# A change to a kernel

A Trainium2 kernel in raw Bass. Each change is traced through the code before it is run; then its result is given, and at the end why.

## The inputs

From the reference program:

~~~python
kernel_name = 'mk_cond_resid_d2_seqx_r4_5b225a'
~~~

The reference program's inputs, by name, type and shape:

~~~text
x: float32 [2, 1024, 256]
cond_1024: float32 [2, 256]
L0_cond_base_layer: float32 [256, 256]
L0_cond_w1: float32 [256, 256]
L0_cond_b1: float32 [256]
L0_cond_w2: float32 [256, 4096]
L0_cond_b2: float32 [4096]
L0_cond_ln_g: float32 [256]
L0_cond_ln_b: float32 [256]
L1_cond_Wx: float32 [256, 256]
L1_cond_Wh: float32 [256, 256]
L1_cond_b: float32 [256]
~~~

## The kernel

This version passes the check below. Parts that the changes do not touch are left out, as marked.

~~~python
from contextlib import ExitStack
import numpy as np
import concourse.bass as bass
from concourse import mybir
F32, F16 = mybir.dt.float32, mybir.dt.float16
ACT, ALU = mybir.ActivationFunctionType, mybir.AluOpType
P = 128
NB = 2
T = 1024
D = 256
NM = D // P
RANK = 8
COLS = NM * NB
BLOCK = 32
HALF = BLOCK // 2
NBLOCK = T // BLOCK
SCALE = 256.0
LN_EPS = 1e-5
A, B = 0, 1
def cond_recurrence(nc, x, cond, base, w1, b1, w2, b2, ln_g, ln_b, wx, wh, b, out):
    ctx = ExitStack()
    with ctx:
        def sb(name, shape, dt=F32):
            return ctx.enter_context(nc.sbuf_tensor(name, shape, dt))
        def pb(name, shape, dt=F32):
            return ctx.enter_context(nc.psum_tensor(name, shape, dt))
        def sem(name):
            return ctx.enter_context(nc.semaphore(name))
        ident = sb("ident", [P, P])
        ident16 = sb("ident16", [P, P], F16)
        wh_f = sb("wh_f", [P, NM, D])
        wx_f = sb("wx_f", [P, NM, D])
# ... lines 33 to 35 left out
        wh_s = sb("wh_s", [P, 2, NM, D], F16)
        wx_s = sb("wx_s", [P, 2, NM, D], F16)
        base_s = sb("base_s", [P, 2, NM, D], F16)
        lay_s = sb("lay_s", [P, 2, NB, NM, D], F16)
# ... lines 40 to 44 left out
        cond_r = sb("cond_r", [NB, D])
        cond_n = sb("cond_n", [NB, D])
        cond_c = sb("cond_c", [P, COLS])
        stats = sb("stats", [NB, 6])
        mv = sb("mv", [NB, 2])
        veps = sb("veps", [NB, 1])
        rstd = sb("rstd", [NB, 2])
        warm = sb("warm", [NB, 1])
        vec_r = sb("vec_r", [3 * NM, P])
        vec_c = sb("vec_c", [P, 3, NM])
        ae = sb("ae", [P, NM, NB])
# ... lines 56 to 63 stand in the diff
        xa_s = sb("xa_s", [NB * 4 * RANK, 2, NB, BLOCK], F16)
        x_in = sb("x_in", [P, P])
        x_f = sb("x_f", [P, BLOCK, NM, NB])
        x_s = sb("x_s", [P, 2, NM, NB, BLOCK], F16)
        y_new = sb("y_new", [P, BLOCK, NM, NB])
        y_cur = sb("y_cur", [P, BLOCK, NM, NB])
        y_s = sb("y_s", [P, 2, BLOCK, NM, NB], F16)
        h_f = sb("h_f", [P, BLOCK, COLS])
        h_pre = sb("h_pre", [P, 2, NM, NB], F16)
        h_rnd = sb("h_rnd", [P, 2, NM, NB], F16)
        h_lo = sb("h_lo", [P, 2, NM, NB], F16)
        o_sum = sb("o_sum", [P, HALF * COLS])
        o_row = sb("o_row", [HALF * COLS, P])
        acc = [pb(f"acc{par}", [P, 512]) for par in range(2)]
        pre = [pb(f"pre{half}", [P, NM, 512]) for half in range(2)]
        p_w = pb("p_w", [P, 512])
        p_f = pb("p_f", [P, 512])
        s_cond, s_vec, s_w1, s_b2, s_base = sem("s_cond"), sem("s_vec"), sem("s_w1"), sem("s_b2"), sem("s_base")
        s_w2 = [sem(f"s_w2_{n}") for n in range(4 * NM)]
        s_wh, s_wx, s_b, s_bw = sem("s_wh"), sem("s_wx"), sem("s_b"), sem("s_bw")
        s_ident = sem("s_ident")
        s_ones = sem("s_ones")
        s_hi = sem("s_hi")
        s_split = sem("s_split")
# ... lines 88 to 95 left out
        s_hmm = sem("s_hmm")
        s_hid = sem("s_hid")
        s_hidhi = sem("s_hidhi")
        s_w2hi = sem("s_w2hi")
        s_w2lo = sem("s_w2lo")
        s_abcol = sem("s_abcol")
        s_abst = sem("s_abst")
        s_abt = sem("s_abt")
        s_abts = sem("s_abts")
        s_lmm = sem("s_lmm")
        s_basehi = sem("s_basehi")
        s_baselo = sem("s_baselo")
        s_xa = sem("s_xa")
        s_xahi = sem("s_xahi")
        s_xas = sem("s_xas")
        s_layhi = sem("s_layhi")
        s_layer = sem("s_layer")
        s_link = sem("s_link")
        s_sum = [sem("s_sumA"), sem("s_sumB")]
        s_presum = [sem("s_presumA"), sem("s_presumB")]
        s_hpre = [sem("s_hpreA"), sem("s_hpreB")]
        s_hrnd = [sem("s_hrndA"), sem("s_hrndB")]
        s_hf = [sem("s_hfA"), sem("s_hfB")]
# ... lines 119 to 124 stand in the diff
        s_xturn = sem("s_xturn")
        s_xsplit = sem("s_xsplit")
        s_ymm = sem("s_ymm")
        s_ysplit = sem("s_ysplit")
        s_osum = sem("s_osum")
        s_oturn = sem("s_oturn")
        s_orow = sem("s_orow")
        s_store = sem("s_store")
        s_ofree = sem("s_ofree")
        s_own = sem("s_own")
        W2_PIECES = [(q, k) for q in range(4) for k in range(NM)]
        def tile_of_ab(q):
            return slice(q * P * RANK, (q + 1) * P * RANK)
        x_rows = x.rearrange("b t (m p) -> t m b p", p=P)
        out_rows = out.rearrange("b t (m p) -> t m b p", p=P)
        cols = lambda ap: ap.rearrange("p t m b -> p (t m b)")
        def take(eng, s, n):
            eng.wait_ge(s, n)
            eng.sem_clear(s)
        PARTS = [(0, 0), (1, 0), (0, 1), (1, 1)]
        LAYER = [(bb, mo, ki, pw, px) for bb in range(NB) for mo in range(NM) for ki in range(NM) for pw, px in PARTS]
        PRODUCTS = [(mo, None, 0, 0) for mo in range(NM)] + [(mo, ki, pw, py) for mo in range(NM) for ki in range(NM)
# ... lines 147 to 152 stand in the diff
            return slice(at, at + COLS)
        block = ctx.enter_context(nc.Block())
        @block.sync
        def _(sync):
            def load_w2(n):
                q, k = W2_PIECES[n]
# ... lines 159 to 171 stand in the diff
            sync.wait_ge(s_xfree, 1)
            sync.dma_start(x_in[:, :], x_rows[BLOCK:2 * BLOCK]).then_inc(s_xload, 16)
            sync.sem_inc(s_ofree, 1)
            def store(q, t0, more=True):
                sync.wait_ge(s_orow, q + 1)
                sync.dma_start(out_rows[t0], o_row[:, :]).then_inc(s_store, 16)
                sync.wait_ge(s_store, (q + 1) * 16)
                if more:
                    sync.sem_inc(s_ofree, 1)
            with sync.Fori(0, NBLOCK - 2) as i:
                sync.wait_ge(s_xfree, i + 2)
                sync.dma_start(x_in[:, :], x_rows[bass.ds((i + 2) * BLOCK, BLOCK)]).then_inc(s_xload, 16)
                for half in range(2):
                    store(i * 2 + half, bass.ds(i * BLOCK + half * HALF, HALF))
            for q in range(2 * (NBLOCK - 2), 2 * NBLOCK):
                store(q, slice(q * HALF, (q + 1) * HALF), more=q < 2 * NBLOCK - 1)
        @block.gpsimd
        def _(pool):
            nc.gpsimd.memset(ident[:, :], 0.0).then_inc(s_ident, 1)
# ... lines 191 to 203 stand in the diff
            pool.wait_ge(s_b, 16)
            step(1, nc.gpsimd.tensor_scalar(b_row[:, :], b_row[:, :], SCALE, None, ALU.mult))
            step(2, nc.gpsimd.tensor_copy(b_parts[:, 0, :], b_row[:, :]))
            step(3, nc.gpsimd.tensor_sub(b_rest[:, :], b_row[:, :], b_parts[:, 0, :]))
            step(4, nc.gpsimd.tensor_copy(b_parts[:, 1, :], b_rest[:, :]))
            step(5, nc.gpsimd.tensor_sub(b_parts[:, 2, :], b_rest[:, :], b_parts[:, 1, :]))
            pool.wait_ge(s_ones, 2)
# ... lines 211 to 221 stand in the diff
                for bb, mo, ki, pw, px in todo:
                    last = nc.tensor.matmul(py[:, mo, bb, :], lay_s[:, pw, bb, ki, mo * P:(mo + 1) * P],
                                            x_s[:, px, ki, bb, :], start=(bb, mo, ki, pw, px) == LAYER[0],
                                            stop=True, skip_group_check=True)
                return last
            def input_products(half, todo):
                t = slice(half * HALF, (half + 1) * HALF)
                for mo, ki, pw, py in todo:
                    dst = pre[half][:, mo, 0:HALF * NB]
                    out_channels = slice(mo * P, (mo + 1) * P)
                    if ki is None:
                        last = nc.tensor.matmul(dst, b_w[:, out_channels], ones[:, :], start=True, stop=True,
                                                skip_group_check=True)
                    else:
                        last = nc.tensor.matmul(dst, wx_s[:, pw, ki, out_channels], y_s[:, py, t, ki, :],
                                                start=False, stop=True, skip_group_check=True)
# ... lines 238 to 243 stand in the diff
            def chain_step(half, u, last=False):
                par = u % 2
                full = acc[par][:, z_cols(half, u)].rearrange("p (m b) -> p m b", b=NB)
                def onto(dst, pw, mo, ki, h):
                    return nc.tensor.matmul(dst, wh_s[:, pw, ki, mo * P:(mo + 1) * P], h[:, par, ki, :],
                                            start=False, stop=True, skip_group_check=True)
                for ki in range(NM):
                    pe.wait_ge(s_hpre[half], NM * u + ki + 1)
                    for mo in range(NM):
                        for pw in range(2):
                            onto(full[:, mo, :], pw, mo, ki, h_pre)
                if not last:
                    pe.wait_ge(s_hrnd[half], u + 1)
                    for mo in range(NM):
                        for ki in range(NM):
                            done = onto(pre[half][:, mo, u * NB:(u + 1) * NB], 0, mo, ki, h_rnd)
                        done.then_inc(s_presum[half], 1)
                pe.wait_ge(s_hlo[half], u + 1)
                for mo, ki in TILES:
# ... lines 263 to 272 stand in the diff
                    if 0 <= fill < 3 and not (last and half == B):
                        if fill == 0 and half == B:
# ... lines 275 to 280 stand in the diff
                    if u == 6 and not first:
                        clear_states(1 - half)
                    if u == 7 and not first:
                        pe.sem_clear(s_hlo[1 - half])
                    if half == A and not last:
                        if u == 5:
                            turn_x()
                        if u == LAYERS + 1:
                            take(pe, s_xsplit, 1)
                        if LAYERS < u <= LAYERS + 5:
                            product = layer_products(share(LAYER, 7, u - LAYERS - 1))
                        if u == LAYERS + 5:
                            product.then_inc(s_ymm, 1)
# ... lines 294 to 297 left out
            pe.wait_ge(s_vec, 48)
            nc.tensor.transpose(p_w[:, 64:64 + 3 * NM], vec_r[:, :], ident[0:3 * NM, 0:3 * NM]).then_inc(s_turn0, 1)
            pe.wait_ge(s_norm, 1)
            for k in range(NM):
                last = nc.tensor.transpose(acc[0][:, k * NB:(k + 1) * NB], cond_n[:, k * P:(k + 1) * P],
                                           ident[0:NB, 0:NB])
            last.then_inc(s_turn0, 1)
            pe.wait_ge(s_ae, 1)
            pe.wait_ge(s_w1, 16)
            for mo in range(NM):
                for k in range(NM):
# ... lines 309 to 315 stand in the diff
                for pw, ready in ((0, s_w2hi), (1, s_w2lo)):
                    pe.wait_ge(ready, n + 1)
                    for r in range(RANK):
                        c = 64 + (q * RANK + r) * 2 * NB
# ... lines 320 to 326 stand in the diff
                    q = 2 * side + k
                    done = nc.tensor.matmul(pre[A][0:NB * 4 * RANK, bank, k * P:(k + 1) * P],
                                            ab_st[:, q].rearrange("p b s r -> p (b s r)"), ident16[:, :],
# ... lines 330 to 337 stand in the diff
                    for pw, px in PARTS:
# ... lines 339 to 362 stand in the diff
                                               xa_s[:, px, :, :].rearrange("p b t -> p (b t)"),
                                               start=False, stop=True, skip_group_check=True)
            product.then_inc(s_ymm, 1)
            for par in range(2):
                nc.tensor.matmul(acc[par][:, 0:HALF * COLS], ident16[:, :], ident16[:, 0:HALF * COLS], start=True,
                                 stop=True, skip_group_check=True)
            pe.wait_ge(s_abts, 2)
            for bb in range(NB):
# ... lines 371 to 386 stand in the diff
                half_steps(A)
# ... lines 388 to 394 stand in the diff
                nc.scalar.activation(h_pre[:, n % 2, m, :], src, func, scale=scale).then_inc(s_hpre[(n // HALF) % 2], 1)
            def give_h(n, src, func, scale, rounded=True, final=False):
                half = (n // HALF) % 2
                if not final:
                    nc.scalar.activation(p_f[:, 0:COLS], src, func, scale=scale).then_inc(s_hf[half], 1)
                if rounded:
# ... lines 401 to 420 stand in the diff
            def w2_high(n):
                q, k = W2_PIECES[n]
                act.wait_ge(s_w2[n], 16)
                nc.scalar.copy(w2_s[:, 0, k, tile_of_ab(q)], w2_f[:, k, tile_of_ab(q)]).then_inc(s_w2hi, 1)
            for n in range(3):
                w2_high(n)
            act.wait_ge(s_hmm, 1)
            act.wait_ge(s_vecc, 1)
            for m in range(NM):
                for dst in (hid_s[:, m, 0, :], hid[:, m, :]):
                    last = nc.scalar.activation(dst, p_w[:, 256 + m * NB:256 + (m + 1) * NB], ACT.Gelu, bias=vec_c[:, 2, m:m + 1])
            last.then_inc(s_hidhi, 1)
            def high(dst, src, s):
                act.wait_ge(s, 16)
                nc.scalar.activation(dst[:, 0].rearrange("p k n -> p (k n)"),
                                     src[:, :, :].rearrange("p k n -> p (k n)"), ACT.Copy,
# ... lines 437 to 458 stand in the diff
                half_block(A)
            half_block(B)
            half_block(A)
            half_block(B, last=True)
        @block.vector
        def _(dve):
            px = p_w[:, 0:P].rearrange("p (t m b) -> p m b t", m=NM, b=NB)
            def keep_x():
                take(dve, s_xturn, 1)
                nc.vector.tensor_copy(cols(x_f[:, :, :, :]), p_w[:, 0:P]).then_inc(s_xfree, 1)
            def split_x_high():
                nc.vector.tensor_copy(x_s[:, 0], px).then_inc(s_own, 1)
            def split_x_low():
                dve.wait_ge(s_own, 1)
                nc.vector.tensor_sub(x_s[:, 1], px, x_s[:, 0]).then_inc(s_xsplit, 1)
            def finish_y():
                take(dve, s_ymm, 1)
                py = p_w[:, P:2 * P].rearrange("p (m b t) -> p t m b", m=NM, b=NB)
                nc.vector.scalar_tensor_tensor(y_new[:, :, :, :], x_f[:, :, :, :], 2.0, py,
                                               ALU.mult, ALU.add).then_inc(s_own, 1)
            def split_y_high():
                dve.wait_ge(s_own, 2)
                nc.vector.tensor_copy(cols(y_s[:, 0]), cols(y_new[:, :, :, :])).then_inc(s_own, 1)
            def split_y_low():
                take(dve, s_own, 3)
                nc.vector.tensor_sub(cols(y_s[:, 1]), cols(y_new[:, :, :, :]), cols(y_s[:, 0])).then_inc(s_ysplit, 1)
            def keep_y():
                nc.vector.tensor_copy(cols(y_cur[:, :, :, :]), cols(y_new[:, :, :, :])).then_inc(s_own, 1)
                take(dve, s_own, 1)
            def sum_out(half):
# ... lines 489 to 497 stand in the diff
                at = half * (HALF // 2) * COLS
                full = acc[par][:, at:at + (HALF // 2) * COLS].rearrange("p (t m b) -> p t m b", m=NM, b=NB)
                nc.vector.tensor_copy(full, early).then_inc(s_seed[par], 1)
            def chain_step(half, u):
                par = u % 2
                dve.wait_ge(s_hf[half], u + 1)
# ... lines 504 to 517 stand in the diff
                            sum_out(1 - half)
                        if u == 1:
                            dve.sem_clear(s_hf[1 - half])
                            dve.sem_clear(s_hkeep[1 - half])
                        if u == 2 and half == A:
                            keep_y()
                        if u == 3:
                            row_out()
                    if SEED - 1 <= u < SEED + 1 and not (last and half == B):
                        if u == SEED - 1:
                            take(dve, s_fill, 1)
                        dve.wait_ge(s_hkeep[half], u + 1)
                        seed(1 - half, (u - 1) % 2)
                    if half == B and not last and u == 0:
                        split_y_low()
                    if half == B or last:
                        continue
                    if u == 6:
                        keep_x()
                    if u == 7:
                        split_x_high()
                    if u == LAYERS:
                        split_x_low()
                    if u == LAYERS + 6:
# ... lines 542 to 552 stand in the diff
            linked(nc.vector.tensor_scalar(veps[:, :], mv[:, 1:2], LN_EPS, None, ALU.add))
            dve.sem_inc(s_var, 1)
            dve.wait_ge(s_sqrt, 1)
            linked(nc.vector.reciprocal(rstd[:, 0:1], rstd[:, 1:2]))
            linked(nc.vector.tensor_scalar(rstd[:, 1:2], rstd[:, 0:1], rstd[:, 0:1], veps[:, 0:1], ALU.mult, ALU.mult))
            linked(nc.vector.tensor_scalar(rstd[:, 1:2], rstd[:, 1:2], -0.5, 1.5, ALU.mult, ALU.add))
            linked(nc.vector.tensor_mul(rstd[:, 0:1], rstd[:, 0:1], rstd[:, 1:2]))
            nc.vector.tensor_scalar(cond_n[:, :], cond_r[:, :], mv[:, 0:1], rstd[:, 0:1],
                                    ALU.subtract, ALU.mult).then_inc(s_norm, 1)
            dve.wait_ge(s_turn0, 1)
            nc.vector.tensor_copy(cond_c[:, :], p_w[:, 0:COLS]).then_inc(s_condc, 1)
            nc.vector.tensor_copy(vec_c[:, :, :].rearrange("p v m -> p (v m)"),
                                  p_w[:, 64:64 + 3 * NM]).then_inc(s_vecc, 1)
            dve.wait_ge(s_vecc, 1)
            dve.wait_ge(s_turn0, 2)
            for k in range(NM):
                last = nc.vector.tensor_scalar(ae[:, k, :], acc[0][:, k * NB:(k + 1) * NB], vec_c[:, 0, k:k + 1],
                                               vec_c[:, 1, k:k + 1], ALU.mult, ALU.add)
            last.then_inc(s_ae, 1)
            def w2_low(n):
                q, k = W2_PIECES[n]
                dve.wait_ge(s_w2hi, n + 1)
                nc.vector.tensor_sub(w2_s[:, 1, k, tile_of_ab(q)], w2_f[:, k, tile_of_ab(q)],
# ... lines 576 to 606 stand in the diff
                st = ab_st[:, q].rearrange("p q b s r -> p (q b) s r")
# ... lines 608 to 633 stand in the diff
                half_steps(A)
            half_steps(B)
            half_steps(A, last=True)
# ... lines 637 to 643 stand in the diff
    from concourse.bass_utils import run_bass_kernel_spmd
    ins = dict(x=x, cond=cond_1024, base=L0_cond_base_layer, w1=L0_cond_w1, b1=L0_cond_b1, w2=L0_cond_w2,
               b2=L0_cond_b2, ln_g=L0_cond_ln_g, ln_b=L0_cond_ln_b, wx=L1_cond_Wx, wh=L1_cond_Wh, b=L1_cond_b)
    nc = bacc.Bacc("TRN2", target_bir_lowering=False, num_devices=1)
    arrays, args = {}, {}
# ... lines 649 to 652 left out
    args["out"] = nc.dram_tensor("out_dram", (NB, T, D), F32, kind="ExternalOutput").ap()
# ... lines 654 to 656 left out
~~~

## The check

Each version is built for the chip and then run in the instruction-level simulator with its race detector on. The run must end, and the outputs must be finite and agree with the reference within bounds. A version can fail by a data race, a semaphore race, a deadlock, NaN or inf, wrong values, a read of memory that it has not written, or a refusal by the build. The simulator fills memory that was never written with NaN and refuses most reads of bytes that still belong to an earlier tile.

## Change 1, to the kernel above

~~~diff
--- before.py
+++ after.py
@@ -56,8 +56,7 @@
         hid = sb("hid", [P, NM, NB])
         hid_s = sb("hid_s", [P, NM, 2, NB], F16)
         w2_s = sb("w2_s", [P, 2, NM, 2 * D * RANK], F16)
-        ab_sum = sb("ab_sum", [P, 4, RANK, NB])
-        b2_c = sb("b2_c", [P, 4, RANK])
+        b2_q = sb("b2_q", [4, P * RANK])
         ab_f = sb("ab_f", [P, 4, NB, RANK])
         ab_st = sb("ab_st", [P, 4, NB, 4, RANK], F16)
         ab_t = sb("ab_t", [NB * 4 * RANK, 4, P], F16)
@@ -119,6 +118,9 @@
         s_hlo = [sem("s_hloA"), sem("s_hloB")]
         s_hkeep = [sem("s_hkeepA"), sem("s_hkeepB")]
         s_fill = sem("s_fill")
+        s_b2turn, s_b2seed = sem("s_b2turn"), sem("s_b2seed")
+        s_xhi0, s_yhi0, s_ylo0, s_yrest = sem("s_xhi0"), sem("s_yhi0"), sem("s_ylo0"), sem("s_yrest")
+        s_laysum = sem("s_laysum")
         s_seed = [sem("s_seed0"), sem("s_seed1")]
         s_xload = sem("s_xload")
         s_xfree = sem("s_xfree")
@@ -147,6 +149,7 @@
                                                              for pw, py in PARTS]
         INPUT = sorted(PRODUCTS, key=lambda product: product[0])
         TILES = [(mo, ki) for mo in range(NM) for ki in range(NM)]
+        BASE = [(bb, c, pw) for bb in range(NB) for c in range(2 * NM) for pw in range(2)]
         FILL, FIRST_FILL, LAYERS, SEED = 2, 6, 8, 10
         def z_cols(half, u):
             at = (half * (HALF // 2) + u // 2) * COLS
@@ -159,13 +162,11 @@
                 sync.dma_start(w2_f[:, k, tile_of_ab(q)], w2[k * P:(k + 1) * P, tile_of_ab(q)]).then_inc(s_w2[n], 16)
             sync.dma_start(cond_r[:, :], cond).then_inc(s_cond, 16)
             load_w2(0)
-            for n, v in enumerate((ln_g, ln_b, b1)):
-                sync.dma_start(vec_r[n * NM:(n + 1) * NM, :], v.rearrange("(m p) -> m p", p=P)).then_inc(s_vec, 16)
             sync.dma_start(w1_f[:, :, :], w1.rearrange("(k p) n -> p k n", p=P)).then_inc(s_w1, 16)
-            load_w2(1)
-            sync.dma_start(x_in[:, :], x_rows[0:BLOCK]).then_inc(s_xload, 16)
-            for n in range(2, len(W2_PIECES)):
+            for n in range(1, len(W2_PIECES)):
                 load_w2(n)
+                if n == 3:
+                    sync.dma_start(x_in[:, :], x_rows[0:BLOCK]).then_inc(s_xload, 16)
             sync.dma_start(base_f[:, :, :], base.rearrange("(k p) n -> p k n", p=P)).then_inc(s_base, 16)
             sync.dma_start(wh_f[:, :, :], wh.rearrange("(k p) n -> p k n", p=P)).then_inc(s_wh, 16)
             sync.dma_start(wx_f[:, :, :], wx.rearrange("(k p) n -> p k n", p=P)).then_inc(s_wx, 16)
@@ -191,13 +192,13 @@
             nc.gpsimd.memset(ident16[:, :], 0.0).then_inc(s_ident, 1)
             nc.gpsimd.memset(ones[:, :], 1.0).then_inc(s_ones, 1)
             nc.gpsimd.memset(b_w[:, :], 0.0).then_inc(s_ones, 1)
-            nc.gpsimd.memset(xa_s[:, :, :, :], 0.0).then_inc(s_ones, 1)
+            nc.gpsimd.memset(ab_st[:, :, :, :, :], 0.0).then_inc(s_ones, 1)
             pool.wait_ge(s_ident, 2)
             for e in (ident, ident16):
                 nc.gpsimd.affine_select(out=e[:, :], in_=e[:, :], compare_op=ALU.not_equal, fill=1.0,
                                         base=0, pattern=[[-1, P]], channel_multiplier=1).then_inc(s_ident, 1)
             pool.dma_start(b_row[:, :], b.rearrange("(a n) -> a n", a=1)).then_inc(s_b, 16)
-            pool.dma_start(b2_c[:, :, :], b2.rearrange("(q p r) -> p q r", q=4, r=RANK)).then_inc(s_b2, 16)
+            pool.dma_start(b2_q[:, :], b2.rearrange("(q n) -> q n", q=4)).then_inc(s_b2, 16)
             def step(n, ins):
                 ins.then_inc(s_bparts, 1)
                 pool.wait_ge(s_bparts, n)
@@ -211,11 +212,15 @@
             pool.dma_start(b_w[0:3, :], b_parts[0:1, :, :]).then_inc(s_bw, 16)
         @block.tensor
         def _(pe):
+            turned = [0]
             def turn_x():
-                take(pe, s_xload, 16)
+                turned[0] += 1
+                pe.wait_ge(s_xload, 16 * turned[0])
                 nc.tensor.transpose(p_w[:, 0:P], x_in[:, :], ident[:, :]).then_inc(s_xturn, 1)
-            def turn_out():
-                take(pe, s_osum, 1)
+            def turn_out(last=False):
+                pe.wait_ge(s_osum, 1)
+                if not last:
+                    pe.sem_clear(s_osum)
                 nc.tensor.transpose(p_w[0:HALF * COLS, 0:P], o_sum[:, :], ident[:, :]).then_inc(s_oturn, 1)
             def layer_products(todo):
                 py = p_w[:, P:2 * P].rearrange("p (m b t) -> p m b t", m=NM, b=NB)
@@ -238,6 +243,18 @@
                 return last
             def share(todo, n, k):
                 return todo[k * n:(k + 1) * n]
+            def base_products(todo):
+                for bb, c, pw in todo:
+                    cols_c = slice(c * P, (c + 1) * P)
+                    last = nc.tensor.matmul(pre[B][:, bb, cols_c], ident16[:, :],
+                                            base_s[:, pw].rearrange("p k n -> p (k n)")[:, cols_c],
+                                            start=(bb, c, pw) == BASE[0], stop=True, skip_group_check=True)
+                return last
+            def state_products(todo, h):
+                for pw, mo, ki in todo:
+                    last = nc.tensor.matmul(pre[A][:, mo, 0:NB], wh_s[:, pw, ki, mo * P:(mo + 1) * P], h[:, 0, ki, :],
+                                            start=False, stop=True, skip_group_check=True)
+                return last
             def clear_states(half):
                 pe.sem_clear(s_hpre[half])
                 pe.sem_clear(s_hrnd[half])
@@ -263,10 +280,17 @@
                     done = onto(full[:, mo, :], 0, mo, ki, h_lo)
                 done.then_inc(s_sum[half], 1)
             def half_steps(half, first=False, last=False):
-                for u in range(HALF):
-                    if u >= SEED and u < SEED + 2 and not (last and half == B):
-                        take(pe, s_seed[u % 2], 1)
+                for u in range(1 if first else 0, HALF):
+                    seeded = (SEED <= u < SEED + 2 and not (last and half == B)) or (first and u < 3)
+                    if seeded:
+                        pe.wait_ge(s_seed[u % 2], 1)
                     chain_step(half, u, last=last and half == B and u == HALF - 1)
+                    if seeded:
+                        pe.sem_clear(s_seed[u % 2])
+                    if first and u < 5:
+                        summed = base_products(share(BASE, 2, u + 3))
+                        if u % 2 == 0:
+                            summed.then_inc(s_laysum, 1)
                     if u == 1 and not first:
                         turn_out()
                     fill = u - (FIRST_FILL if first else FILL)
@@ -275,6 +299,7 @@
                             take(pe, s_ysplit, 1)
                         if first and fill == 0:
                             pe.wait_ge(s_layer, 2 * NB)
+                            pe.wait_ge(s_yrest, 1)
                         filled = input_products(1 - half, share(INPUT, 6, fill))
                         if fill == 2:
                             filled.then_inc(s_fill, 1)
@@ -309,7 +334,15 @@
                     last = nc.tensor.matmul(p_w[:, 256 + mo * NB:256 + (mo + 1) * NB], w1_f[:, k, mo * P:(mo + 1) * P],
                                             ae[:, k, :], start=k == 0, stop=k == NM - 1)
             last.then_inc(s_hmm, 1)
+            pe.wait_ge(s_b2, 16)
+            for r in range(RANK):
+                nc.tensor.transpose(acc[1][:, 64 + 4 * r:64 + 4 * (r + 1)],
+                                    b2_q[:, :].rearrange("q (p r) -> q r p", r=RANK)[:, r, :], ident[0:4, 0:4])
+            pe.wait_ge(s_ones, 3)
+            nc.tensor.matmul(acc[0][:, 64:64 + P], ident16[:, :], ab_st[:, 0:2].rearrange("p q b s r -> p (q b s r)"),
+                             start=True, stop=True, skip_group_check=True).then_inc(s_b2turn, 1)
             pe.wait_ge(s_hid, 1)
+            pe.wait_ge(s_b2seed, 1)
             for n, (q, k) in enumerate(W2_PIECES):
                 if n == 2:
                     turn_x()
@@ -320,7 +353,7 @@
                         w = w2_s[:, pw, k, tile_of_ab(q)].rearrange("p (d r) -> p r d", r=RANK)
                         last = nc.tensor.matmul(acc[0][:, c:c + 2 * NB], w[:, r, :],
                                                 hid_s[:, k].rearrange("p s b -> p (s b)"),
-                                                start=n == 0 and pw == 0 and r == 0, stop=True, skip_group_check=True)
+                                                start=False, stop=True, skip_group_check=True)
             last.then_inc(s_abcol, 1)
             def turn_ab(side, bank):
                 for k in range(NM):
@@ -330,8 +363,7 @@
                                             start=k == 0, stop=True, skip_group_check=True)
                 done.then_inc(s_abt, 1)
             py = p_w[:, P:2 * P].rearrange("p (m c) -> p m c", m=NM)
-            take(pe, s_xsplit, 1)
-            pe.wait_ge(s_basehi, 1)
+            pe.wait_ge(s_xsplit, 1)
             pe.wait_ge(s_baselo, 1)
             for mo in range(NM):
                 for ki in range(NM):
@@ -339,24 +371,22 @@
                         nc.tensor.matmul(py[:, mo, :], base_s[:, pw, ki, mo * P:(mo + 1) * P],
                                          x_s[:, px, ki, :, :].rearrange("p b t -> p (b t)"),
                                          start=mo + ki + pw + px == 0, stop=True, skip_group_check=True)
-            for bb in range(NB):
-                for pw in range(2):
-                    nc.tensor.matmul(pre[B][:, bb, :], ident16[:, :], base_s[:, pw].rearrange("p k n -> p (k n)"),
-                                     start=pw == 0, stop=True, skip_group_check=True)
             pe.wait_ge(s_abst, 1)
             turn_ab(1, 0)
             pe.wait_ge(s_abst, 2)
-            for ki in range(NM):
-                for px in range(2):
-                    xa = nc.tensor.matmul(acc[1][0:NB * 4 * RANK, 0:NB * BLOCK],
-                                          ab_st[:, ki].rearrange("p b s r -> p (b s r)"),
-                                          x_s[:, px, ki, :, :].rearrange("p b t -> p (b t)"),
-                                          start=ki + px == 0, stop=True, skip_group_check=True)
+            for bb in range(NB):
+                rows = slice(bb * 4 * RANK, (bb + 1) * 4 * RANK)
+                for ki in range(NM):
+                    for px in range(2):
+                        xa = nc.tensor.matmul(acc[1][rows, bb * BLOCK:(bb + 1) * BLOCK],
+                                              ab_st[:, ki, bb].rearrange("p s r -> p (s r)"), x_s[:, px, ki, bb, :],
+                                              start=ki + px == 0, stop=True, skip_group_check=True)
             xa.then_inc(s_xa, 1)
             turn_ab(0, 1)
+            base_products(share(BASE, 4, 0))
+            pe.sem_clear(s_xsplit)
             pe.wait_ge(s_abts, 1)
-            pe.wait_ge(s_xas, NB)
-            pe.wait_ge(s_ones, 3)
+            pe.wait_ge(s_xas, 1)
             for mo in range(NM):
                 for px in range(2):
                     product = nc.tensor.matmul(py[:, mo, :], ab_t[:, 2 + mo, :],
@@ -371,16 +401,26 @@
                 rows = slice(bb * 4 * RANK, (bb + 1) * 4 * RANK)
                 for k in range(NM):
                     layer = nc.tensor.matmul(pre[B][:, bb, k * D:(k + 1) * D], ab_t[rows, k, :],
-                                             ab_t[rows, 2:4, :].rearrange("p k d -> p (k d)"), start=False, stop=True,
-                                             skip_group_check=True)
+                                             ab_t[rows, 2:4, :].rearrange("p k d -> p (k d)"), start=bb == 1 and k == 0,
+                                             stop=True, skip_group_check=True)
                 layer.then_inc(s_lmm, 1)
-            take(pe, s_ysplit, 1)
-            pe.wait_ge(s_split, 1)
             pe.wait_ge(s_bw, 16)
-            input_products(A, INPUT).then_inc(s_fill, 1)
-            for par in range(2):
-                take(pe, s_seed[par], 1)
-            pe.wait_ge(s_split, 2)
+            input_products(A, [product for product in INPUT if product[1] is None])
+            pe.wait_ge(s_hi, 2)
+            pe.wait_ge(s_hpre[A], NM)
+            state_products([(0, mo, ki) for mo, ki in TILES], h_pre)
+            pe.wait_ge(s_hlo[A], 1)
+            state_products([(0, mo, ki) for mo, ki in TILES], h_lo)
+            pe.wait_ge(s_split, 3)
+            state_products([(1, mo, 0) for mo in range(NM)], h_pre)
+            pe.wait_ge(s_yhi0, 1)
+            input_products(A, [product for product in INPUT if product[1] is not None and product[3] == 0])
+            pe.wait_ge(s_ylo0, 1)
+            input_products(A, [product for product in INPUT if product[1] is not None and product[3] == 1])
+            pe.wait_ge(s_split, 4)
+            for mo in range(NM):
+                state_products([(1, mo, 1)], h_pre).then_inc(s_presum[A], 1)
+            base_products(share(BASE, 4, 1)).then_inc(s_laysum, 1)
             half_steps(A, first=True)
             for _ in range(NBLOCK - 2):
                 half_steps(B)
@@ -388,7 +428,7 @@
             half_steps(B)
             half_steps(A, last=True)
             half_steps(B, last=True)
-            turn_out()
+            turn_out(last=True)
         @block.scalar
         def _(act):
             def give_pre(n, m, src, func, scale):
@@ -401,20 +441,42 @@
                     nc.scalar.activation(h_rnd[:, n % 2].rearrange("p m b -> p (m b)"), src, func,
                                          scale=scale).then_inc(s_hrnd[half], 1)
                 nc.scalar.activation(h_f[:, (n - 1) % BLOCK, :], src, func, scale=scale).then_inc(s_hkeep[half], 1)
+            def layer_high(bb, k, ready, n):
+                act.wait_ge(ready, n)
+                nc.scalar.copy(lay_s[:, 0, bb, k, :], pre[B][:, bb, k * D:(k + 1) * D]).then_inc(s_layhi, 1)
+            def first_step():
+                for m in range(NM):
+                    act.wait_ge(s_presum[A], m + 1)
+                    give_pre(1, m, pre[A][:, m, 0:NB], ACT.Tanh, 1.0 / SCALE)
+                src = pre[A][:, :, 0:NB]
+                nc.scalar.activation(p_f[:, 0:COLS].rearrange("p (m b) -> p m b", b=NB), src, ACT.Tanh,
+                                     scale=1.0 / SCALE).then_inc(s_hf[A], 1)
+                nc.scalar.activation(h_rnd[:, 1], src, ACT.Tanh, scale=1.0 / SCALE).then_inc(s_hrnd[A], 1)
+                nc.scalar.activation(h_f[:, 0, :].rearrange("p (m b) -> p m b", b=NB), src, ACT.Tanh,
+                                     scale=1.0 / SCALE).then_inc(s_hkeep[A], 1)
             def half_block(half, first=False, last=False):
-                for u in range(HALF):
+                for u in range(1 if first else 0, HALF):
                     final = last and u == HALF - 1
                     n = half * HALF + u + 1
                     if not final:
                         for m in range(NM):
                             act.wait_ge(s_presum[half], NM * u + m + 1)
                             give_pre(n, m, pre[half][:, m, u * NB:(u + 1) * NB], ACT.Tanh, 1.0 / SCALE)
-                    act.wait_ge(s_sum[half], u + 1)
+                    act.wait_ge(s_sum[half], u if first else u + 1)
                     give_h(n, acc[u % 2][:, z_cols(half, u)], ACT.Tanh, 1.0 / SCALE,
                            rounded=not (last and u >= HALF - 2), final=final)
                     if u == 1 and not first:
                         act.sem_clear(s_presum[1 - half])
                         act.sem_clear(s_sum[1 - half])
+                    if first and u in (1, 3, 5):
+                        bb, k = divmod((u + 1) // 2, NM)
+                        layer_high(bb, k, s_laysum, (u + 1) // 2)
+                    if first and u == 6:
+                        act.wait_ge(s_yrest, 1)
+                        nc.scalar.copy(y_cur[:, :, :, :].rearrange("p t m b -> p (t m b)"),
+                                       y_new[:, :, :, :].rearrange("p t m b -> p (t m b)"))
+            for n, v in enumerate((ln_g, ln_b, b1)):
+                act.dma_start(vec_r[n * NM:(n + 1) * NM, :], v.rearrange("(m p) -> m p", p=P)).then_inc(s_vec, 16)
             act.wait_ge(s_var, 1)
             nc.scalar.activation(rstd[:, 1:2], veps[:, :], ACT.Sqrt).then_inc(s_sqrt, 1)
             nc.scalar.activation(warm[:, :], veps[:, :], ACT.Gelu)
@@ -437,22 +499,25 @@
                                      scale=SCALE).then_inc(s_hi, 1)
             for n in range(3, len(W2_PIECES)):
                 w2_high(n)
+                if n == 5:
+                    act.wait_ge(s_xturn, 1)
+                    nc.scalar.copy(cols(x_f[:, :, :, :]), p_w[:, 0:P]).then_inc(s_xfree, 1)
+                    nc.scalar.copy(x_s[:, 0], p_w[:, 0:P].rearrange("p (t m b) -> p m b t", m=NM, b=NB)).then_inc(s_xhi0, 1)
             act.wait_ge(s_base, 16)
             nc.scalar.copy(base_s[:, 0].rearrange("p k n -> p (k n)"),
                            base_f[:, :, :].rearrange("p k n -> p (k n)")).then_inc(s_basehi, 1)
-            high(wx_s, wx_f, s_wx)
-            high(wh_s, wh_f, s_wh)
             act.wait_ge(s_condc, 1)
             for m in range(NM):
                 give_pre(0, m, cond_c[:, m * NB:(m + 1) * NB], ACT.Copy, 1.0)
             give_h(0, cond_c[:, :], ACT.Copy, 1.0)
+            high(wx_s, wx_f, s_wx)
+            high(wh_s, wh_f, s_wh)
             for n, side in enumerate((1, 0)):
                 act.wait_ge(s_abt, n + 1)
                 nc.scalar.copy(ab_t[:, 2 * side:2 * side + 2, :].rearrange("p q d -> p (q d)"),
                                pre[A][0:NB * 4 * RANK, n, 0:NM * P]).then_inc(s_abts, 1)
-            for bb in range(NB):
-                act.wait_ge(s_lmm, bb + 1)
-                nc.scalar.copy(lay_s[:, 0, bb].rearrange("p k n -> p (k n)"), pre[B][:, bb, :]).then_inc(s_layhi, 1)
+            layer_high(0, 0, s_lmm, 1)
+            first_step()
             half_block(A, first=True)
             for _ in range(NBLOCK - 2):
                 half_block(B)
@@ -489,9 +554,12 @@
                 steps = slice(half * HALF, (half + 1) * HALF)
                 nc.vector.tensor_add(o_sum[:, :], cols(y_cur[:, steps]),
                                      h_f[:, steps, :].rearrange("p t c -> p (t c)")).then_inc(s_osum, 1)
-            def row_out():
-                take(dve, s_oturn, 1)
-                take(dve, s_ofree, 1)
+            def row_out(last=False):
+                dve.wait_ge(s_oturn, 1)
+                dve.wait_ge(s_ofree, 1)
+                if not last:
+                    dve.sem_clear(s_oturn)
+                    dve.sem_clear(s_ofree)
                 nc.vector.tensor_copy(o_row[:, :], p_w[0:HALF * COLS, 0:P]).then_inc(s_orow, 1)
             def seed(half, par):
                 early = pre[half][:, :, 0:HALF * NB].rearrange("p m (t q b) -> p t q m b", q=2, b=NB)[:, :, par]
@@ -504,14 +572,18 @@
                 nc.vector.tensor_sub(h_lo[:, par].rearrange("p m b -> p (m b)"), p_f[:, 0:COLS],
                                      h_pre[:, par].rearrange("p m b -> p (m b)")).then_inc(s_hlo[half], 1)
             def layer_low(bb, k):
-                dve.wait_ge(s_layhi, bb + 1)
+                dve.wait_ge(s_layhi, bb * NM + k + 1)
                 nc.vector.tensor_sub(lay_s[:, 1, bb, k, :], pre[B][:, bb, k * D:(k + 1) * D],
                                      lay_s[:, 0, bb, k, :]).then_inc(s_layer, 1)
             def half_steps(half, first=False, last=False):
-                for u in range(HALF):
+                for u in range(1 if first else 0, HALF):
                     chain_step(half, u)
-                    if first and u < 2 * NB:
-                        layer_low(u // NM, u % NM)
+                    if first and u == 1:
+                        y_high0(B)
+                        dve.wait_ge(s_yhi0, 2)
+                        y_low0(B, s_yrest)
+                    if first and 2 <= u < 2 + 2 * NB:
+                        layer_low((u - 2) // NM, (u - 2) % NM)
                     if not first:
                         if u == 0:
                             dve.wait_ge(s_hkeep[half], 1)
@@ -542,11 +614,22 @@
                         finish_y()
                     if u == LAYERS + 7:
                         split_y_high()
+            def y_new0(half):
+                t = slice(half * HALF, (half + 1) * HALF)
+                py = p_w[:, P:2 * P].rearrange("p (m b t) -> p t m b", m=NM, b=NB)
+                return nc.vector.scalar_tensor_tensor(y_new[:, t], x_f[:, t], 2.0, py[:, t], ALU.mult, ALU.add)
+            def y_high0(half):
+                t = slice(half * HALF, (half + 1) * HALF)
+                nc.vector.tensor_copy(cols(y_s[:, 0, t]), cols(y_new[:, t])).then_inc(s_yhi0, 1)
+            def y_low0(half, done):
+                t = slice(half * HALF, (half + 1) * HALF)
+                nc.vector.tensor_sub(cols(y_s[:, 1, t]), cols(y_new[:, t]), cols(y_s[:, 0, t])).then_inc(done, 1)
             count = [0]
             def linked(ins):
                 count[0] += 1
                 ins.then_inc(s_link, 1)
                 dve.wait_ge(s_link, count[0])
+            nc.vector.memset(acc[1][0:NB * 4 * RANK, 0:NB * BLOCK], 0.0)
             dve.wait_ge(s_cond, 16)
             linked(nc.vector.bn_stats(stats[:, :], cond_r[:, :]))
             linked(nc.vector.bn_aggr(mv[:, :], stats[:, :]))
@@ -576,31 +659,32 @@
                                      w2_s[:, 0, k, tile_of_ab(q)]).then_inc(s_w2lo, 1)
             for n in range(2):
                 w2_low(n)
+            dve.wait_ge(s_b2turn, 1)
+            pab = acc[0][:, 64:64 + 4 * RANK * 2 * NB].rearrange("p (c s b) -> p s b c", s=2, b=NB)
+            b2_c = acc[1][:, 64:64 + 4 * RANK].rearrange("p (r q) -> p q r", q=4)
+            for bb in range(NB):
+                seeded = nc.vector.tensor_copy(pab[:, 1, bb].rearrange("p (q r) -> p q r", r=RANK), b2_c)
+            seeded.then_inc(s_b2seed, 1)
             dve.wait_ge(s_hidhi, 1)
             nc.vector.tensor_sub(hid_s[:, :, 1, :], hid[:, :, :], hid_s[:, :, 0, :]).then_inc(s_hid, 1)
-            def low(dst, src, n):
-                dve.wait_ge(s_hi, n + 1)
-                nc.vector.scalar_tensor_tensor(
-                    dst[:, 1].rearrange("p k n -> p (k n)"), src[:, :, :].rearrange("p k n -> p (k n)"), SCALE,
-                    dst[:, 0].rearrange("p k n -> p (k n)"), ALU.mult, ALU.subtract).then_inc(s_split, 1)
+            def low(dst, src, k, n):
+                dve.wait_ge(s_hi, n)
+                nc.vector.scalar_tensor_tensor(dst[:, 1, k, :], src[:, k, :], SCALE, dst[:, 0, k, :],
+                                               ALU.mult, ALU.subtract).then_inc(s_split, 1)
             for n in range(2, len(W2_PIECES)):
                 w2_low(n)
-                if n == 4:
-                    keep_x()
-                    split_x_high()
-                    split_x_low()
+                if n == 5:
+                    dve.wait_ge(s_xhi0, 1)
+                    nc.vector.tensor_sub(x_s[:, 1], px, x_s[:, 0]).then_inc(s_xsplit, 1)
             dve.wait_ge(s_basehi, 1)
             nc.vector.tensor_sub(base_s[:, 1].rearrange("p k n -> p (k n)"), base_f[:, :, :].rearrange("p k n -> p (k n)"),
                                  base_s[:, 0].rearrange("p k n -> p (k n)")).then_inc(s_baselo, 1)
-            dve.wait_ge(s_b2, 16)
+            chain_step(A, 0)
+            low(wx_s, wx_f, 0, 1)
             dve.wait_ge(s_abcol, 1)
-            pab = acc[0][:, 64:64 + 4 * RANK * 2 * NB].rearrange("p (c s b) -> p s c b", s=2, b=NB)
-            linked(nc.vector.tensor_add(ab_sum[:, :, :, :].rearrange("p q r b -> p (q r) b"), pab[:, 1],
-                                        b2_c[:, :, :].rearrange("p q r -> p (q r)").unsqueeze(2)
-                                        .broadcast_to([P, 4 * RANK, NB])))
             for bb in range(NB):
-                last = nc.vector.tensor_add(ab_f[:, :, bb, :], ab_sum[:, :, :, bb],
-                                            pab[:, 0, :, bb].rearrange("p (q r) -> p q r", r=RANK))
+                last = nc.vector.tensor_reduce(ab_f[:, :, bb, :], pab[:, :, bb].rearrange("p s (q r) -> p q r s", r=RANK),
+                                               mybir.AxisListType.X, ALU.add)
             linked(last)
             for side, hi, lo in ((1, slice(0, 4, 2), slice(1, 4, 2)), (0, slice(0, 2), slice(2, 4))):
                 q = slice(2 * side, 2 * side + 2)
@@ -608,26 +692,24 @@
                 full = ab_f[:, q].rearrange("p q b r -> p (q b) r").unsqueeze(2).broadcast_to([P, 2 * NB, 2, RANK])
                 linked(nc.vector.tensor_copy(st[:, :, hi, :], full))
                 nc.vector.tensor_sub(st[:, :, lo, :], full, st[:, :, hi, :]).then_inc(s_abst, 1)
-            def rows_of(bb):
-                return slice(bb * 4 * RANK, (bb + 1) * 4 * RANK)
-            dve.wait_ge(s_ones, 3)
+            low(wx_s, wx_f, 1, 1)
             dve.wait_ge(s_xa, 1)
-            for bb in range(NB):
-                nc.vector.tensor_copy(xa_s[rows_of(bb), 0, bb, :],
-                                      acc[1][rows_of(bb), bb * BLOCK:(bb + 1) * BLOCK]).then_inc(s_xahi, 1)
-            for bb in range(NB):
-                dve.wait_ge(s_xahi, bb + 1)
-                nc.vector.tensor_sub(xa_s[rows_of(bb), 1, bb, :], acc[1][rows_of(bb), bb * BLOCK:(bb + 1) * BLOCK],
-                                     xa_s[rows_of(bb), 0, bb, :]).then_inc(s_xas, 1)
-            low(wx_s, wx_f, 0)
-            finish_y()
-            split_y_high()
-            split_y_low()
-            low(wh_s, wh_f, 1)
-            take(dve, s_fill, 1)
-            for par in range(2):
+            xa = acc[1][0:NB * 4 * RANK, 0:NB * BLOCK].rearrange("p (b t) -> p b t", b=NB)
+            linked(nc.vector.tensor_copy(xa_s[:, 0], xa))
+            nc.vector.tensor_sub(xa_s[:, 1], xa, xa_s[:, 0]).then_inc(s_xas, 1)
+            low(wh_s, wh_f, 0, 2)
+            dve.wait_ge(s_ymm, 1)
+            linked(y_new0(A))
+            y_high0(A)
+            dve.wait_ge(s_yhi0, 1)
+            y_low0(A, s_ylo0)
+            low(wh_s, wh_f, 1, 2)
+            y_new0(B).then_inc(s_link, 1)
+            dve.sem_clear(s_ymm)
+            dve.wait_ge(s_presum[A], NM)
+            for par in (1, 0):
                 seed(A, par)
-            keep_y()
+            dve.wait_ge(s_link, count[0] + 1)
             half_steps(A, first=True)
             for _ in range(NBLOCK - 2):
                 half_steps(B)
@@ -637,7 +719,7 @@
             half_steps(B, last=True)
             dve.wait_ge(s_hkeep[A], 1)
             sum_out(B)
-            row_out()
+            row_out(last=True)
 def kernel(x, cond_1024, L0_cond_base_layer, L0_cond_w1, L0_cond_b1, L0_cond_w2, L0_cond_b2, L0_cond_ln_g,
            L0_cond_ln_b, L1_cond_Wx, L1_cond_Wh, L1_cond_b):
     import concourse.bacc as bacc
~~~

### Trace

1. Hunks, in order.
   - Buffers: `ab_sum` and `b2_c` go; `b2_q` [4, 1024] fp32 comes. Semaphores `s_b2turn`, `s_b2seed`, `s_xhi0`, `s_yhi0`, `s_ylo0`, `s_yrest`, `s_laysum` are new. `BASE` has 2·4·2 = 16 entries.
   - sync: `vec_r` loads move to ACT; the first x load comes after w2 piece 3.
   - Pool: `ab_st` is memset instead of `xa_s`; b2 is loaded by rows.
   - PE: `turn_x` counts; clears move; `base_products` and `state_products` are new; the first half starts at u = 1; b2 goes through acc[1] into acc[0]; xa is computed per batch.
   - ACT: `layer_high` and `first_step` are new; x_f, x_s high and y_cur are copied here.
   - DVE: acc[1] memset, b2 seed, `tensor_reduce`, y in halves, seeds in the order (1, 0).

2. b2 path. The transpose for r reads `b2_q[q, 8p+r]` and writes acc[1] column 64+4r+q. The view "p (r q) -> p q r" gives b2 as (q p r), matching the old layout. The zero matmul covers acc[0] columns 64..191 (2·2·4·8 = 128) with `start=True`, so its bits are set. DVE copies b2 into the s = 1 slots, and PE waits `s_b2seed` 1. The later w2 matmuls have `start=False` and add on set bits, as the Trainium skill's PSUM page describes. The `ab_st` memset is the third `s_ones` increment, and PE waits 3. Values close.

3. xa. Is the off-diagonal of acc[1][0:64, 0:64] defined? DVE memsets it first. Batch 0 writes rows 0..31, columns 0..31; batch 1 writes rows 32..63, columns 32..63. Each `start=True` clears bits in its own quadrant, not data. The b2 transposes touch columns 64..95 only. The full copy into `xa_s[:, 0]` reads products or zeros.

4. `s_xturn`. ACT waits 1 without clearing, so it stays 1; PE's `turn_x` at u = 5 makes it 2. Can `keep_x` at u = 6 pass on the stale 1? DVE first waits `s_hf[A]` 7, which ACT gives after `s_sum[A]` 6, the sum of chain_step(6), issued after `turn_x` at u = 5. Matmuls complete in program order, so both increments precede the wait and the clear. `s_xload` waits 16·k with 32 loads and 32 turns, and each later load is gated by `s_xfree`.

5. First-step counts. `s_hpre[A]` is 2 after n = 0 and 4 after `first_step`; chain_step(1) waits 3 and 4. `s_presum[A]` is 2 after the prologue; chain_step(1) makes it 4, and ACT at u = 1 waits 3 and 4. `s_sum[A]` is 1 after chain_step(1), matching `u if first`. `s_hlo[A]` is 1 from DVE's chain_step(A, 0) and 2 at u = 1. Bias, h_pre·hi, h_lo·hi, h_pre·lo and all input parts reach pre[A] columns 0:2. The sum is complete.

6. Deadlock. DVE's chain_step(A, 0) needs ACT's `give_h(0)`, which needs `s_condc`. PE needs `s_abst`, then DVE needs `s_xa`; ACT's `s_abts` follows `s_abt`; DVE's `s_ymm` follows `s_abts` 1 and `s_xas` 1. No cycle appears.

7. Layer sums. The prologue does BASE 0..3 and 4..7 (batch 0); u = 1, 2, 3, 4 do 8–9, 10–11, 12–13, 14–15. `s_laysum` is 1, 2, 3 after the prologue, u = 2 and u = 4. ACT at u = 1, 3, 5 waits 1, 2, 3. Columns are complete when read. `start=bb == 1 and k == 0` clears bank 1 once; k = 1 overwrites on clear bits.

8. Banks. pre[B][:, 0] is one 2 KiB bank. ACT's `layer_high(0, 0, s_lmm, 1)` reads columns 0:256. PE later runs `base_products(share(BASE, 4, 1))` into columns 256:512 of that bank. What orders them? PE's waits are `s_bw`, `s_hi` 2, `s_hpre`, `s_hlo`, `s_split` 3, `s_yhi0`, `s_ylo0`, `s_split` 4. ACT posts its share of these before `layer_high(0, 0)`, and DVE's come without `s_layhi`. Nothing orders the pair. The columns differ but the bank and quadrants are the same; the Trainium skill's PSUM page says such a pair collides.

9. The same at u = 3. ACT waits `s_sum[A]` 3, runs `give_h`, then `layer_high(1, 0)` reads bank 1 columns 0:256. PE, right after that sum, issues BASE 12–13 into bank 1 columns 256:384. Only duration separates them.

10. Seeds. DVE waits `s_presum[A]` 2 and seeds par 1 then par 0, reading both banks of pre[A]. ACT's `first_step` reads the same banks on the same trigger, with no order. PE at u = 1 waits only `s_seed[1]`, then writes pre[A] columns 2:4 after `s_hrnd` 2, while `seed(A, 0)` may still read that bank. Bytes are disjoint (even steps against step 1); the bank is not.

11. Does the unchanged code tolerate such pairs? Its `dve.wait_ge(s_hkeep[half], u + 1)` before `seed(1 - half, (u - 1) % 2)`, and PE's wait at u = 10, guard columns of the other half, which no byte overlap needs. That kernel separates banks on purpose, and the new prologue does not.

12. Remaining. `y_new` is complete before `s_yrest`; PE waits it before filling B. `s_layer` 4 precedes the overwrite of pre[B]. `s_own` is 0 on entering the first half, so its later counts hold. `b2_q` costs 4 KiB, and the visible large buffers are far from the limit.

13. Values, counts and byte-level order hold. The weak places are PSUM pairs of different engines on one bank with no ordering line (steps 8 to 10), the earliest being `layer_high(0, 0)` and the `seed`/`first_step` reads in the prologue. The forecast is a PSUM bank race, with real doubt, since the columns of the write pairs never overlap and durations mostly keep the write pairs apart.

Verdict before the run: it fails with a data race (chance of passing: 45 in 100).

### Result

The version failed with a data race.

~~~text
PsumBankConflict: PSUM bank conflict (core 0): PE WRITE(pre1) and the earlier Activation READ(pre1) both use PSUM bank 4, partitions 0-31, and nothing orders them: the earlier instruction is Activation instruction #30 and engine PE is only synchronized with Activation instructions through #29.
Prior Instruction I-23891 : ACT TensorCopy wait:S[s_lmm]>=1 out=[dt.float16@lay_s_set:[[2048, 128], [1, 256]]] in=[dt.float32@pre1_set:[[1024, 128], [1, 256]]]  update:S[s_layhi]++1
Current Instruction I-424 :  PE Matmult out=[dt.float32@pre1_set+256:[[1024, 128], [1, 128]]] in=[dt.float16@base_s_set+256:[[1024, 128], [1, 128]], dt.float16@ident16_set:[[128, 128], [1, 128]]] start_tensor_calc=False stop_tensor_calc=True tile_size=(128, 128) tile_position=(0, 0) 
~~~

## Trying a fix

Step 8 found this: PE I-424, `pre1_set+256`, is the first product of `base_products(share(BASE, 4, 1))`; ACT I-23891, instruction #30, is `layer_high(0, 0, s_lmm, 1)`; PE knows ACT through #29. Steps 9 and 10 hold too; ACT and DVE layer reads share banks likewise.

~~~diff
--- before.py
+++ after.py
@@ -288,8 +288,6 @@
                     if seeded:
                         pe.sem_clear(s_seed[u % 2])
-                    if first and u < 5:
-                        summed = base_products(share(BASE, 2, u + 3))
-                        if u % 2 == 0:
-                            summed.then_inc(s_laysum, 1)
+                    if first and u < 3:
+                        base_products(share(BASE, 4, u + 1)).then_inc(s_laysum, 1)
                     if u == 1 and not first:
                         turn_out()
@@ -421,4 +419,5 @@
             for mo in range(NM):
                 state_products([(1, mo, 1)], h_pre).then_inc(s_presum[A], 1)
+            pe.wait_ge(s_layhi, 1)
             base_products(share(BASE, 4, 1)).then_inc(s_laysum, 1)
             half_steps(A, first=True)
@@ -469,7 +468,7 @@
                         act.sem_clear(s_presum[1 - half])
                         act.sem_clear(s_sum[1 - half])
-                    if first and u in (1, 3, 5):
-                        bb, k = divmod((u + 1) // 2, NM)
-                        layer_high(bb, k, s_laysum, (u + 1) // 2)
+                    if first and u < 4:
+                        bb, k = divmod(u, NM)
+                        layer_high(bb, k, s_laysum, 1 + 2 * bb)
                     if first and u == 6:
                         act.wait_ge(s_yrest, 1)
@@ -501,5 +500,5 @@
                 w2_high(n)
                 if n == 5:
-                    act.wait_ge(s_xturn, 1)
+                    take(act, s_xturn, 1)
                     nc.scalar.copy(cols(x_f[:, :, :, :]), p_w[:, 0:P]).then_inc(s_xfree, 1)
                     nc.scalar.copy(x_s[:, 0], p_w[:, 0:P].rearrange("p (t m b) -> p m b t", m=NM, b=NB)).then_inc(s_xhi0, 1)
@@ -573,5 +572,5 @@
                                      h_pre[:, par].rearrange("p m b -> p (m b)")).then_inc(s_hlo[half], 1)
             def layer_low(bb, k):
-                dve.wait_ge(s_layhi, bb * NM + k + 1)
+                dve.wait_ge(s_layhi, (bb + 1) * NM)
                 nc.vector.tensor_sub(lay_s[:, 1, bb, k, :], pre[B][:, bb, k * D:(k + 1) * D],
                                      lay_s[:, 0, bb, k, :]).then_inc(s_layer, 1)
@@ -708,5 +707,6 @@
             dve.sem_clear(s_ymm)
             dve.wait_ge(s_presum[A], NM)
-            for par in (1, 0):
+            dve.wait_ge(s_hkeep[A], 2)
+            for par in (0, 1):
                 seed(A, par)
             dve.wait_ge(s_link, count[0] + 1)
~~~

PE now waits for `s_layhi` 1; bank 1 of `pre[B]` is complete at `s_laysum` 3 before ACT reads it, and DVE follows both reads. `s_hkeep[A]` 2 and seeds in the order 0, 1 separate `pre[A]`. Step 4 misplaced a sum: `s_hf[A]` 7 follows chain_step(5), so `keep_x` could pass on a stale `s_xturn`; ACT now clears it. DVE's `s_layhi` 4 at u = 4 needs only ACT's u = 3. Another hidden pair is the remaining risk. Chance of passing: 77 in 100.

The patched version passed the check.

The run confirms that the version with all six edits passes; it was not run on a chip. The waits and the moved products separate the unordered accesses, so the patch cures the fault. It gives up the spread of base products over u = 1 to 4, now u = 1 and 2, the seed order (1, 0), the overlap of the seeds with `first_step`, and the overlap of BASE 4 to 7 with `layer_high(0, 0)`. No run tested one edit alone, so neither the cleared `s_xturn` nor any other edit is separately proven.

## Why change 1 failed

The deciding rule is in the Trainium skill's PSUM page: two engines may not use one bank and quadrant at the same time, whatever the columns. Before the change every base product came ahead of the layer products, so `s_lmm` followed the last of these writes to the bank that ACT then read, and no base product came later.

By the skill page an actual overlap on a chip raises `PSUM_COLLISION` and can corrupt the read, so a chip run could be harmed (not run).

The trace in hindsight. The forecast was right. Step 8 decided it, with the exact pair and the right list of waits.

Step 4 holds a wrong count: "`s_hf[A]` 7, which ACT gives after `s_sum[A]` 6, the sum of chain_step(6)". The seventh comes at ACT's u = 5, after `s_sum[A]` 5, which the last matmul of chain_step(5) posts ahead of that `turn_x` in PE's queue. So `keep_x` can take the stale 1: likely a second fault, which no run showed. In the patched version ACT clears that 1. Step 13's "Values, counts and byte-level order hold" falls with it.

Steps 9 and 10 name real unordered pairs that no run reported. The patched version orders both: ACT reads batch 1 at `s_laysum` 3, and the seeds wait `s_hkeep[A]` 2 and come in the order 0, 1. Missed beside step 10: `s_hrnd` is posted before the `h_f` read of `pre[A]`, which the same wait now covers through the seeds. Missed beside step 9: DVE's `layer_low(0, 0)` and ACT's `layer_high(0, 1)` could read one bank together. Step 13's "durations mostly keep the write pairs apart" was a guess.

To carry over. When a prologue splits a PSUM accumulation so that another engine reads finished columns early, check every later matmul into that bank and quadrant, not only those columns, and every access to it by a third engine. When a take becomes a wait without a clear, recount the next wait on that semaphore.
